# A change to a kernel

A Trainium2 kernel in Tile for eight cores. Each change is traced through the code before it is run; then its result is given, and at the end why.

## The inputs

From the reference program:

~~~python
kernel_name = 'mk_recurrent_d1_jaxref_r8_fec977'
~~~

The reference program's inputs, by name, type and shape, before any split over the cores:

~~~text
L0_attn_x: bfloat16 [1, 2048, 128]
L0_attn_Wq: bfloat16 [128, 128]
L0_attn_Wk: bfloat16 [128, 128]
L0_attn_Wv: bfloat16 [128, 128]
L0_attn_Wo: bfloat16 [128, 128]
L0_attn_gamma: bfloat16 [128]
L0_attn_beta: bfloat16 [128]
L0_ffn_ln1_w: bfloat16 [128]
L0_ffn_ln2_w: bfloat16 [128]
L0_ffn_Wq: bfloat16 [128, 128]
L0_ffn_bq: bfloat16 [128]
L0_ffn_Wk: bfloat16 [128, 32]
L0_ffn_bk: bfloat16 [32]
L0_ffn_Wv: bfloat16 [128, 32]
L0_ffn_bv: bfloat16 [32]
L0_ffn_qn_w: bfloat16 [8]
L0_ffn_kn_w: bfloat16 [8]
L0_ffn_Wg: bfloat16 [8, 8]
L0_ffn_bg: bfloat16 [8]
L0_ffn_Wo: bfloat16 [128, 128]
L0_ffn_bo: bfloat16 [128]
L0_ffn_Wr: bfloat16 [128, 8]
L0_ffn_br: bfloat16 [8]
L0_ffn_W1: bfloat16 [8, 128, 512]
L0_ffn_b1: bfloat16 [8, 512]
L0_ffn_W2: bfloat16 [8, 256, 128]
L0_ffn_b2: bfloat16 [8, 128]
~~~

## The kernel

This version passes the check below. Parts that the changes do not touch are left out, as marked.

~~~python
import numpy as np
import ml_dtypes
import concourse.bass as bass
from concourse import mybir
from contextlib import ExitStack
F32 = mybir.dt.float32
BF16 = mybir.dt.bfloat16
I32 = mybir.dt.int32
U32 = mybir.dt.uint32
ALU = mybir.AluOpType
ACTF = mybir.ActivationFunctionType
AX = mybir.AxisListType
ET = mybir.EngineType
SC = float(1.0 / np.sqrt(8.0))
BIG = 3.0e38
GUARD = 60.0
VORD = [0, 1, 15, 2, 14, 3, 13, 4, 12, 5, 11, 6, 10, 7, 9, 8]
VPOS = {kt: i for i, kt in enumerate(VORD)}
NA = 4
def input_shard_spec():
    return {}
def _tables():
    p = np.arange(128)
    r = p % 32
    cm = np.zeros((128, 8), np.float32)
    cm[:, 0] = r // 8 == 0
    cm[:, 1] = r // 8 == 1
    cm[:, 2] = (r == 16) | (r == 17)
    iota8 = np.broadcast_to(np.arange(8, dtype=np.float32), (128, 8))
    bones = (p[:, None] // 8 == p[None, :] // 8).astype(np.float32) * (r[:, None] < 16)
    hm16 = (p[:, None] // 8 == np.arange(16)[None, :]).astype(np.float32)
    ident = np.eye(128, dtype=np.float32)
    cf = np.concatenate([cm, iota8, hm16, ident], 1).astype(np.float32)
    inv = 1.0 / 10000.0 ** (np.arange(0, 8, 2, dtype=np.float32) / 8)
    t = np.arange(2048, dtype=np.float32)
    fr = np.outer(t, inv.astype(np.float32)).astype(np.float32)
    cos, sin = np.cos(fr).astype(np.float32), np.sin(fr).astype(np.float32)
    cos8 = np.concatenate([cos, cos], 1)
    sin8 = np.concatenate([-sin, sin], 1)
    rep = (p[None, :] % 8 == np.arange(8)[:, None]).astype(np.float32)
    pc = np.zeros((8, 128, 84), np.float32)
    for c in range(8):
        for e in range(2):
            tt = 8 * (128 * e + p) + c
            pc[c, :, 8 * e : 8 * e + 8] = cos8[tt]
            pc[c, :, 16 + 8 * e : 24 + 8 * e] = sin8[tt]
            tt = 256 * c + 128 * e + p
            pc[c, :, 48 + 8 * e : 56 + 8 * e] = cos8[tt]
            pc[c, :, 64 + 8 * e : 72 + 8 * e] = sin8[tt]
        pc[c, :, 80] = c
        pc[c, :, 32:48] = p[:, None] <= 8 * np.arange(16)[None, :] + c
    return cf, ident, rep, pc, bones
def _pack(units):
    full = [b for u in units for b in u if b["w"] * b["U"] == 512]
    half = [b for u in units for b in u if b["w"] * b["U"] == 256]
    ch = []
    rest = {0: 0, 1: 4, 2: 2}[len(full) % 3]
    while len(full) > rest:
        ch.append(full[:3])
        full = full[3:]
    while full:
        ch.append(full[:2] + half[:1])
        full, half = full[2:], half[1:]
    while half:
        n = 3 if len(half) == 3 else 2
        ch.append(half[:n])
        half = half[n:]
    return ch
def _paired(nk, t0, q0, U):
    W = 16 * nk
    units = []
    for k in range(nk // 2 + 1):
        w = W if 2 * k < nk else W // 2
        pieces = [(t0 + k, q0 + 16 * k, W - 16 * k, 0, True)]
        if 0 < 2 * k < nk:
            pieces.append((t0 + nk - k, q0 + W - 16 * k, 16 * k, W - 16 * k, True))
        units.append([dict(u=(t0, k), g=g, U=U, w=w, pieces=pieces) for g in range(4)])
    return units
def seg_chunks(kind):
    if kind == "A":
        return _pack(_paired(16, 0, 0, 2))
    if kind == "F0":
        return _pack(_paired(8, 0, 0, 4))
    units = [[dict(u=(0, k), g=g, U=4, w=128, pieces=[(k, 128, 128, 0, False)]) for g in range(4)] for k in range(8)]
    return _pack(units + _paired(8, 8, 128, 4))
class _Streamed:
    def __init__(self, eng):
        self.eng, self.cols = eng, 0.0
    def matmul(self, out, lhsT, rhs, **kw):
        n = 1
        for d in out.shape[1:]:
            n *= int(d)
        self.cols += n * int(lhsT.shape[0]) / 128 * (0.25 if "tile_position" in kw else 1.0)
        return self.eng.matmul(out, lhsT, rhs, **kw)
    def transpose(self, out, in_, ident):
        self.cols += int(in_.shape[0])
        return self.eng.transpose(out, in_, ident)
def kernel(tc, ins, outs):
    nc = tc.nc
    out = outs[0]
    cf_np, id_np, rep_np, pc_np, bones_np = _tables()
    bf = ml_dtypes.bfloat16
    cf_d = nc.inline_tensor(cf_np, name="cf_tab")
    id_d = nc.inline_tensor(id_np.astype(bf), name="id_tab")
    rep_d = nc.inline_tensor(rep_np.astype(bf), name="rep_tab")
    bones_d = nc.inline_tensor(bones_np.astype(bf), name="bones_tab")
    pc_d = nc.inline_tensor(pc_np, name="pc_tab")
    I = lambda n: ins["L0_" + n]
    x2 = I("attn_x")[:, :, :].rearrange("o t d -> (o t) d")
    V, S, G, PE = nc.vector, nc.scalar, nc.gpsimd, _Streamed(nc.tensor)
    with ExitStack() as st:
        cp = st.enter_context(tc.sbuf_pool(name="cp", bufs=1))
        wp = st.enter_context(tc.sbuf_pool(name="wp", bufs=2))
        pp = st.enter_context(tc.sbuf_pool(name="pp", bufs=7))
        sp = st.enter_context(tc.psum_pool(name="sp", bufs=2))
        mp = st.enter_context(tc.psum_pool(name="mp", bufs=1))
        ap_ = st.enter_context(tc.psum_pool(name="accp", bufs=1))
        st.enter_context(tc.manual_schedule(engines={ET.PE, ET.Activation, ET.DVE, ET.Pool}))
        T = lambda shape, dt, name: cp.tile(shape, dt, name=name)
        pid = nc.sync.partition_id()
        xk = T([128, 2, 128], BF16, "xk")
        xc = x2.rearrange("(c e p) d -> c p e d", c=8, p=128)
        nc.sync.dma_start(out=xk[:], in_=xc[bass.ds(pid, 1)].rearrange("o p e d -> (o p) e d"))
        xl = T([128, 2, 128], BF16, "xl")
        x8 = x2.rearrange("(e p c) d -> c p e d", c=8, p=128)
        nc.sync.dma_start(out=xl[:], in_=x8[bass.ds(pid, 1)].rearrange("o p e d -> (o p) e d"))
        pc = T([128, 84], F32, "pc")
        nc.sync.dma_start(out=pc[:], in_=pc_d[bass.ds(pid, 1)].rearrange("o p f -> (o p) f"))
        def ld(q, shape, dt, name, src):
            t = T(shape, dt, name)
            q.dma_start(out=t[:], in_=src)
            return t
        idb = ld(S, [128, 128], BF16, "idb", id_d[:, :])
        wk_ = ld(S, [128, 128], BF16, "wk_", I("attn_Wk")[:, :])
        wq_ = ld(S, [128, 128], BF16, "wq_", I("attn_Wq")[:, :])
# ... lines 136 to 141 left out
        wv_ = ld(nc.sync, [128, 128], BF16, "wv_", I("attn_Wv")[:, :])
        ln1 = ld(G, [128, 1], BF16, "ln1", I("ffn_ln1_w")[:].unsqueeze(1))
        bqkv = T([128, 192], BF16, "bqkv")
        G.dma_start(out=bqkv[:, 0:128], in_=I("ffn_bq")[:].partition_broadcast(128))
        G.dma_start(out=bqkv[:, 128:160], in_=I("ffn_bk")[:].partition_broadcast(128))
        G.dma_start(out=bqkv[:, 160:192], in_=I("ffn_bv")[:].partition_broadcast(128))
# ... lines 148 to 165 left out
        VA = T([128, 16, 16, 9], BF16, "VA")
        VF = T([128, 16, 4, 9], BF16, "VF")
# ... lines 168 to 175 left out
            def __init__(self, x, nm):
                self.x = x
                self.mv = T([128, 2, 2], F32, "mv" + nm)
                self.rs = T([128, 2], F32, "rs" + nm)
                self.r1 = T([128, 2], F32, "r1" + nm)
                self.o = T([128, 2, 128], BF16, "xn" + nm)
                self.st6 = T([128, 2, 6], F32, "st6" + nm)
                self.l5 = T([128, 2], F32, "l5" + nm)
                self.l6 = T([128, 2], F32, "l6" + nm)
            def stats(self):
                for e in range(2):
                    V.bn_stats(self.st6[:, e, :], self.x[:, e, :])
                for e in range(2):
                    V.bn_aggr(self.mv[:, e, :], self.st6[:, e, :])
            def rstd(self):
                S.activation(self.l5[:], self.mv[:, :, 1], ACTF.Ln, bias=eps5)
                S.activation(self.l6[:], self.mv[:, :, 1], ACTF.Ln, bias=eps11, scale=1.0 + 1e-6)
                S.activation(self.rs[:], self.l5[:], ACTF.Exp, scale=-0.5)
            def norm(self):
                for e in range(2):
                    V.tensor_scalar(
                        self.o[:, e, :], self.x[:, e, :], self.mv[:, e, 0:1], self.rs[:, e : e + 1],
                        ALU.subtract, ALU.mult,
                    )
                V.tensor_tensor(self.l5[:], self.l5[:], self.l6[:], ALU.subtract)
            def rms(self):
                S.activation(self.r1[:], self.l5[:], ACTF.Exp, scale=0.5)
        lk, lq = LN(xk, "k"), LN(xl, "q")
        mvl, rsl = lq.mv, lq.rs
        ps0 = sp.tile([128, 3, 512], F32, name="ps0", tag="s")
        ps1 = sp.tile([128, 3, 512], F32, name="ps1", tag="s")
        psF = mp.tile([128, 2, 192], F32, name="psF", tag="m")
        psKQ = ap_.tile([128, 512], F32, name="psKQ", tag="acc")
        def warm(n, o, fresh=True):
            for _ in range(n):
                PE.matmul(o, zb[:, 0:128], zb[:], start=fresh, stop=fresh, skip_group_check=not fresh)
        psK, psQ = ps0[:, 1, 0:256], ps0[:, 2, 0:256]
        wps = ps0[:, 0, :].bitcast(BF16)
# ... lines 214 to 219 left out
        QA = T([128, 2, 2, 256], BF16, "QA")
# ... lines 221 to 226 left out
        QF = T([128, 4, 256], BF16, "QF")
# ... lines 228 to 231 left out
        ALLG = [list(range(8))]
        flat = lambda t, p: t[:, p].rearrange("c g x -> c (g x)")
        G.memset(K1L[:, 256:260], 0.0)
        warm(4, ps1[:, 1, :])
        PE.transpose(wps[:, 0:128], wk_[:], idb[:])
        PE.transpose(wps[:, 128:256], wq_[:], idb[:])
        S.copy(wkT[:, :, :, 0:16], wps[:, 0:128].rearrange("c (g p x) -> c p g x", g=4, p=2))
        S.copy(wqT[:, :, :, 0:16], wps[:, 128:256].rearrange("c (g p x) -> c p g x", g=4, p=2))
# ... lines 240 to 246 left out
        for e in range(2):
            PE.transpose(pt[:, 128 * e : 128 * e + 128], lk.o[:, e, :], idb[:])
        V.tensor_copy(xnTk[:], pt[:, 0:256])
        PE.matmul(psK, flat(wkT, 0), xnTk[:], start=True, stop=True)
# ... lines 251 to 253 left out
        for e in range(2):
            PE.transpose(pt[:, 256 + 128 * e : 384 + 128 * e], lq.o[:, e, :], idb[:])
        S.copy(xnTq[:], pt[:, 256:512])
        V.tensor_scalar(wfs[:], wf[:], ln1[:], None, ALU.mult)
# ... lines 258 to 266 left out
        def gather(i, dst, src):
            cc.remote_dma_broadcast_einops(dst[:], src[:], remote_sem=cc.sems[i], repeat="R p f -> S p R f")
            cc.wait_inc(cc.sems[i], 16, acquire=[dst[:]])
        gather(0, K0G, K0L)
        gather(1, xnG, xnTk)
        for e in range(2):
            PE.matmul(psF[:, e, 0:128], xnTq[:, 128 * e : 128 * e + 128], wfs[:, 0:128], start=True, stop=True)
        PE.transpose(pwv, wv_[:], idb[:])
        S.copy(wvT[:].rearrange("p (h d) -> p h d", d=8), pwv.rearrange("p (d h) -> p h d", h=16))
        PE.matmul(psKQ[:, 0:256], flat(wkT, 1), xnTk[:], start=True, stop=True)
# ... lines 277 to 281 left out
        def proj(r1, cols):
            for e in range(2):
                V.scalar_tensor_tensor(
                    qkv[:, e, cols], psF[:, e, cols], r1[:, e : e + 1], bqkv[:, cols], ALU.mult, ALU.add
                )
        class Rope:
            def __init__(self, lo, hi, co):
                H = (hi - lo) // 8
                self.n = n = 2 * H * 8
                self.t1 = T([128, n], F32, f"rt1{lo}")
                self.t2 = T([128, n], F32, f"rt2{lo}")
                self.ms = T([128, 2 * H], F32, f"ms{lo}")
                self.sv = qkv[:, :, lo:hi].rearrange("p e (h d) -> p e h d", d=8)
                self.v4 = lambda t: t[:].rearrange("p (e h d) -> p e h d", e=2, d=8)
                bc = lambda a: a.rearrange("p (e d) -> p e d", e=2).unsqueeze(2).to_broadcast([128, 2, H, 8])
                self.cb, self.sb = bc(pc[:, co : co + 16]), bc(pc[:, co + 16 : co + 32])
            def rot_a(self, eng):
                t1, t2, sv, sb = self.v4(self.t1), self.v4(self.t2), self.sv, self.sb
                eng.tensor_tensor(t2[:, :, :, 0:4], sv[:, :, :, 4:8], sb[:, :, :, 0:4], ALU.mult)
                eng.tensor_tensor(t2[:, :, :, 4:8], sv[:, :, :, 0:4], sb[:, :, :, 4:8], ALU.mult)
                V.tensor_tensor(t1, sv, self.cb, ALU.mult)
            def rot_b(self, w=None):
                V.tensor_tensor(self.t1[:], self.t1[:], self.t2[:], ALU.add)
                V.tensor_tensor(self.t2[:], self.t1[:], self.t1[:], ALU.mult)
                if w is not None:
                    t1f = self.t1[:].rearrange("p (a d) -> p a d", d=8)
                    G.tensor_tensor(t1f, t1f, w[:].unsqueeze(1).to_broadcast([128, self.n // 8, 8]), ALU.mult)
                V.tensor_reduce(self.ms[:], self.t2[:].rearrange("p (a d) -> p a d", d=8), AX.X, ALU.add)
            def rms(self):
                S.activation(self.ms[:], self.ms[:], ACTF.Ln, bias=eps6, scale=0.125)
                S.activation(self.ms[:], self.ms[:], ACTF.Exp, scale=-0.5)
                return self.v4(self.t1), self.ms[:].rearrange("p (e h) -> p e h", e=2)
# ... lines 314 to 322 left out
        rq.rot_a(G)
        V.tensor_tensor(ktok[:, :, :, 0:8], k1, kms.unsqueeze(3).to_broadcast([128, 2, 4, 8]), ALU.mult)
        def q_tok():
            q1, qms = rq.v4(rq.t1), rq.ms[:].rearrange("p (e h) -> p e h", e=2)
            for e in range(2):
                V.tensor_tensor(
                    qtok[:, e, :, :, 0:8].rearrange("p j g d -> p g j d"),
                    q1[:, e].rearrange("p (g j) d -> p g j d", g=4),
                    qms[:, e].rearrange("p (g j) -> p g j", g=4).unsqueeze(3).to_broadcast([128, 4, 4, 8]),
                    ALU.mult,
                )
        def f_k():
            ps = mp.tile([128, 256], BF16, name="pkf", tag="m")
            for e in range(2):
                PE.transpose(ps[:, 128 * e : 128 * e + 128], ktok[:, e].rearrange("p g x -> p (g x)"), idb[:])
            V.tensor_copy(kfl[:], ps[:])
            gather(2, kfG, kfl)
        def f_q():
            ps = mp.tile([128, 4, 256], BF16, name="pqf", tag="m")
            for j in range(4):
                for e in range(2):
                    PE.transpose(ps[:, j, 128 * e : 128 * e + 128], qtok[:, e, j].rearrange("p g x -> p (g x)"), idb[:])
            V.tensor_copy(QF[:], ps[:])
        def f_v(half):
            ps = mp.tile([128, 8, 128], BF16, name="pvf", tag="m")
            for i in range(8):
                kt = 8 * half + i
                PE.transpose(ps[:, i, :], kfG[:, kt // 2, 128 * (kt % 2) : 128 * (kt % 2) + 128], idb[:])
            V.tensor_copy(
                VF[:, 8 * half : 8 * half + 8], ps[:].rearrange("p k (g x) -> p k g x", g=4)[:, :, :, 8:17]
            )
        def a_v(b, pool=mp, tag="m"):
            ps = pool.tile([128, 4, 128], F32, name="pva", tag=tag)
            for i in range(4):
                kt = VORD[4 * b + i]
                PE.matmul(ps[:, i, :], xnG[:, kt // 2, 128 * (kt % 2) : 128 * (kt % 2) + 128], wvT[:], start=True, stop=True)
            V.tensor_copy(VA[:, 4 * b : 4 * b + 4, :, 0:8], ps[:].rearrange("p k (h d) -> p k h d", d=8))
        col = lambda n, name: ld(nc.sync, [128, 1], BF16, name, I(n)[:].unsqueeze(1))
        bones = ld(nc.sync, [128, 128], BF16, "bones", bones_d[:, :])
        wo_ = ld(nc.sync, [128, 128], BF16, "wo_", I("attn_Wo")[:, :])
# ... lines 363 to 367 left out
        nc.sync.dma_start(out=wg9[:, 0:8], in_=I("ffn_Wg")[:, :])
        nc.sync.dma_start(out=wg9[:, 8:9], in_=I("ffn_bg")[:].unsqueeze(1))
        wof = ld(nc.sync, [128, 128], BF16, "wof", I("ffn_Wo")[:, :])
        wr = ld(nc.sync, [128, 8], BF16, "wr", I("ffn_Wr")[:, :])
# ... lines 372 to 377 left out
        def big_loads():
            G.tensor_copy(w1[0:1, 0, 0:1], kfG[0:1, 7, 0:1])
            G.tensor_copy(w2[0:1, :, 0, 0], kfG[0:1, 7, 0:2])
            nc.sync.dma_start(out=w1[:], in_=I("ffn_W1")[:, :, :].rearrange("e d f -> d e f"))
            for c in range(2):
                nc.sync.dma_start(
                    out=w2[:, c], in_=I("ffn_W2")[:, 128 * c : 128 * c + 128, :].rearrange("e p d -> p e d")
                )
# ... lines 386 to 391 left out
        def prep_a():
            ps = mp.tile([128, 128], BF16, name="pwo", tag="m")
            PE.transpose(ps[:], wo_[:], idb[:])
            woS = T([128, 128], BF16, "woS")
            woT = T([128, 128], BF16, "woT")
            V.tensor_scalar(woS[:], ps[:], gam[:], None, ALU.mult)
            V.tensor_copy(woT[:], ps[:])
            betb = T([128, 128], BF16, "betb")
            G.tensor_copy(betb[:], bet[:].to_broadcast([128, 128]))
            def more():
                ps2 = mp.tile([128, 2, 128], F32, name="pwc", tag="m")
                PE.matmul(ps2[:, 0, :], onesm[:], woS[:], start=True, stop=True)
                PE.matmul(ps2[:, 1, :], betb[:], woT[:], start=True, stop=True)
                V.tensor_tensor(woC[:], woS[:], ps2[:, 0, :], ALU.subtract)
                V.tensor_copy(bW[:], ps2[:, 1, :])
            return more
        def prep_f():
            pg = mp.tile([128, 9], F32, name="pg", tag="m")
# ... lines 410 to 413 left out
            G.tensor_tensor(
                bd[:], wgr[:, 0:8].unsqueeze(1).to_broadcast([128, 16, 8]),
                hm16.unsqueeze(2).to_broadcast([128, 16, 8]), ALU.mult,
            )
            G.tensor_scalar(wrs[:], wr[:], ln2[:], None, ALU.mult)
            for e in range(2):
                G.tensor_scalar(xnb[:, e, :], xl[:, e, :], mvl[:, e, 0:1], rsl[:, e : e + 1], ALU.subtract, ALU.mult)
            G.tensor_tensor(xnb[:], xnb[:], bo[:].unsqueeze(1).to_broadcast([128, 2, 128]), ALU.add)
        OA = T([128, 2, 128], BF16, "OA")
        OF = T([128, 2, 128], F32, "OF")
        accA = T([128, 512], F32, "accA")
        chA, chF = seg_chunks("A"), [seg_chunks("F0"), seg_chunks("F1")]
        segs = [("A", 0, chA[:NA]), ("F", 0, chF[0]), ("F", 1, chF[1]), ("A", 0, chA[NA:]), ("A", 1, chA)]
        items = [(si, ch) for si, (_, _, chs) in enumerate(segs) for ch in chs]
        NI = len(items)
        seg0 = [sum(len(c) for _, _, c in segs[:i]) for i in range(len(segs) + 1)]
        Pt, pst = {}, {}
        def poff(ch, b):
            return sum(x["U"] * x["w"] for x in ch[:b])
        def scores(idx, lead=0):
            si, ch = items[idx]
            br_, p, _ = segs[si]
            if br_ == "A":
                kG, Q = (K0G if p == 0 else K1G), QA[:, p]
            else:
                kG, Q = kfG, QF[:]
            pst[idx] = ps = sp.tile([128, 3, 512], F32, name="ps", tag="s")
            warm(lead, ps[:, 0, :])
            todo = []
            for b, bk in enumerate(ch):
                rows = slice(32 * bk["g"], 32 * bk["g"] + 32)
                U, w = bk["U"], bk["w"]
                pv = ps[:, b, 0 : U * w].rearrange("p (u c) -> p u c", u=U)
                for i, (kt, q0, n, off, _) in enumerate(bk["pieces"]):
                    todo.append((i, pv[:, :, off : off + n], rows, kt, q0, n))
            for _, o, rows, kt, q0, n in sorted(todo, key=lambda x: x[0]):
# ... lines 450 to 453 left out
        def expo(idx):
            si, ch = items[idx]
            ps = pst.pop(idx)
            Pt[idx] = P = pp.tile([128, 1536], BF16, name="P", tag="P")
            tot = poff(ch, len(ch))
            if all(bk["U"] * bk["w"] == 256 for bk in ch):
                iv, ov = ps[:, 0 : len(ch), 0:256], P[:, 0:tot].rearrange("p (b c) -> p b c", c=256)
            else:
                iv, ov = ps[:].rearrange("p b c -> p (b c)")[:, 0:tot], P[:, 0:tot]
            S.activation(ov, iv, ACTF.Exp, scale=SC)
        def masks(idx):
            ch = items[idx][1]
            P = Pt[idx]
            b0 = 0
            while b0 < len(ch):
                b1_ = b0
                while b1_ < len(ch) and ch[b1_]["u"] == ch[b0]["u"]:
                    b1_ += 1
                bk = ch[b0]
                nu = (b1_ - b0) * bk["U"]
                v = P[:, poff(ch, b0) : poff(ch, b1_)].rearrange("p (u c) -> p u c", c=bk["w"])
                for _, _, _, off, diag in bk["pieces"]:
                    if diag:
                        vv = v[:, :, off : off + 16]
                        V.scalar_tensor_tensor(
                            vv, vv, BIG, mask[:].unsqueeze(1).to_broadcast([128, nu, 16]), ALU.min, ALU.mult
                        )
                b0 = b1_
        units = []
        for si, (_, _, chs) in enumerate(segs):
            by = {}
            for ci, ch in enumerate(chs):
                for b, bk in enumerate(ch):
                    by.setdefault(bk["u"], []).append((seg0[si] + ci, b))
            for k in sorted(by, key=lambda x: max(by[x])):
                units.append((max(t[0] for t in by[k]), si, by[k]))
        acc_of = {}
        def av(ui):
            _, si, blocks = units[ui]
            br_, p, _ = segs[si]
            if si not in acc_of:
                acc_of[si] = ap_.tile([128, 512], F32, name="acc", tag="acc")
                PE.matmul(acc_of[si][:], zb[:, 0:128], zb[:], start=True, stop=False, skip_group_check=True)
            a2 = acc_of[si][:].rearrange("p (u c) -> p u c", u=2 if br_ == "A" else 4)
            qb = 0 if br_ == "A" else 128 * p
            last = ui + 1 == len(units) or units[ui + 1][1] != si
            work = []
            for it, b in blocks:
                ch = items[it][1]
                bk = ch[b]
                g, U, w = bk["g"], bk["U"], bk["w"]
                o = poff(ch, b)
                pv = Pt[it][:, o : o + U * w].rearrange("p (u c) -> p u c", u=U)
                for i, (kt, q0, n, off, _) in enumerate(bk["pieces"]):
                    v = pv[:, :, off : off + n]
                    dst = a2[32 * g : 32 * g + 9, :, q0 - qb : q0 - qb + n]
                    if br_ == "F":
                        work.append((i, 0, dst, VF[:, kt, g, :], v, g))
                    else:
                        for u in range(2):
                            lhs = VA[:, VPOS[kt], 4 * g + 2 * p + u, :]
                            work.append((i, u, dst[:, u], lhs, v[:, u], g))
            work.sort(key=lambda x: (x[0], x[1]))
            for i, (_, _, o, l, r, g) in enumerate(work):
                PE.matmul(
                    o, l, r, start=False, stop=last and i == len(work) - 1,
                    skip_group_check=True, tile_position=(0, 32 * g),
                )
        def finish(si):
            br_, p, _ = segs[si]
            acc = acc_of[si]
            if si == 0:
                V.tensor_copy(accA[:], acc[:])
                return []
            dt_, idn = (F32, idf) if br_ == "F" else (BF16, idb[:])
            ot = wp.tile([128, 512], dt_, name="ot" + br_, tag="ot" + br_)
            if si == 3:
                V.tensor_tensor(ot[:], acc[:], accA[:], ALU.add)
            elif si == 4:
                S.copy(ot[:, 0:256], acc[:, 0:256])
                V.tensor_copy(ot[:, 256:512], acc[:, 256:512])
            else:
                V.tensor_copy(ot[:], acc[:])
            def trans():
                po = mp.tile([128, 4, 4, 32], dt_, name="po", tag="m")
                for i in range(4):
                    PE.transpose(
                        po[:, i].rearrange("p g r -> p (g r)"), ot[:, 128 * i : 128 * i + 128], idn,
                    )
                rc = wp.tile([128, 4, 4], F32, name="rc", tag="rc")
                V.reciprocal(rc[:], po[:, :, :, 8])
                if br_ == "A":
                    Ov = OA[:].rearrange("p e (g j d) -> p e g j d", g=4, d=8)
                    for jj in range(2):
                        V.tensor_tensor(
                            Ov[:, :, :, 2 * p + jj, :], po[:, 2 * jj : 2 * jj + 2, :, 0:8],
                            rc[:, 2 * jj : 2 * jj + 2].unsqueeze(3).to_broadcast([128, 2, 4, 8]), ALU.mult,
                        )
                else:
                    V.tensor_tensor(
                        OF[:, p].rearrange("p (g j d) -> p j g d", g=4, d=8), po[:, :, :, 0:8],
                        rc[:].unsqueeze(3).to_broadcast([128, 4, 4, 8]), ALU.mult,
                    )
            return [trans]
# ... lines 558 to 564 left out
        def guard_sqk():
            G.tensor_tensor(sqk[:, 0, :], K0L[:], K0L[:], ALU.mult)
            G.tensor_tensor(sqk[:, 1, :], K1L[:, 0:256], K1L[:, 0:256], ALU.mult)
        def guard_sqq():
            G.tensor_tensor(sqq[:], QA[:, :, 0, :], QA[:, :, 1, :], ALU.add)
            G.tensor_tensor(sqq[:], sqq[:], sqq[:], ALU.mult)
        def guard_k():
            ps = mp.tile([128, 2, 256], F32, name="pgk", tag="m")
            PE.matmul(ps[:].rearrange("p a b -> p (a b)"), bones[:], sqk[:].rearrange("p a b -> p (a b)"),
                      start=True, stop=True)
            V.tensor_reduce(kn2[:], ps[:], AX.X, ALU.max)
            V.tensor_copy(K1L[:, 256:258], kn2[:])
            gather(3, K1G, K1L)
            exch.close()
        def guard_q():
            ps = mp.tile([128, 2, 256], F32, name="pgq", tag="m")
            PE.matmul(ps[:].rearrange("p a b -> p (a b)"), bones[:], sqq[:].rearrange("p a b -> p (a b)"),
                      start=True, stop=True)
            V.tensor_reduce(qn2[:], ps[:], AX.X, ALU.max)
            G.memset(onec[:], 1.0)
        def guard_flag():
# ... lines 586 to 594 left out
            def total():
                ps = mp.tile([1, 4], F32, name="pfl", tag="m")
                PE.matmul(ps[:, 0:3], onec[:], viol[:], start=True, stop=True)
                fl = T([1, 1], F32, "fl")
                V.tensor_reduce(fl[:], ps[:, 0:3], AX.X, ALU.add)
                V.tensor_copy(flag[:], fl[:])
            return total
        def replay(c, ui):
# ... lines 603 to 611 left out
            KC = T([128, 4, 2048], BF16, "KC")
            QC = T([128, 8, 256], BF16, "QC")
            for i, kG in enumerate((K0G, K1G, kfG, kfG)):
                S.copy(KC[:, i, :].rearrange("p (r f) -> p r f", r=8), kG[:, :, 0:256])
            V.tensor_copy(QC[:, 0:4, :], QA[:].rearrange("p a b q -> p (a b) q"))
# ... lines 617 to 624 left out
            with tc.For_i(0, 8, 1) as it_:
                V.tensor_copy(Qi[:], QC[:, bass.ds(it_, 1), :].rearrange("p o f -> p (o f)"))
                S.copy(Ki[:], KC[:, bass.ds(it_ // 2, 1), :].rearrange("p o f -> p (o f)"))
                for e in range(2):
                    for g in range(4):
                        rows = slice(32 * g, 32 * g + 32)
                        for kb in range(2 * e + 2):
                            ps = mp.tile([128, 512], F32, name="pmx", tag="m")
                            diag = kb >= 2 * e
                            PE.matmul(
                                ps[:], Qi[rows, 128 * e : 128 * e + 128], Ki[rows, 512 * kb : 512 * kb + 512],
                                start=True, stop=not diag,
                            )
                            if diag:
                                PE.matmul(
                                    ps[:], idb[:], mmk[:, 512 * (kb - 2 * e) : 512 * (kb - 2 * e) + 512],
                                    start=False, stop=True,
                                )
# ... lines 643 to 647 left out
                ps = mp.tile([128, 256], BF16, name="pmt", tag="m")
                for e in range(2):
                    PE.transpose(ps[:, 128 * e : 128 * e + 128], mt[:, e].rearrange("p g x -> p (g x)"), idb[:])
                V.tensor_tensor(QC[:, bass.ds(it_, 1), :].rearrange("p o f -> p (o f)"), Qi[:], ps[:], ALU.add)
            V.tensor_copy(QA[:].rearrange("p a b q -> p (a b) q"), QC[:, 0:4, :])
            V.tensor_copy(QF[:], QC[:, 4:8, :])
            acc = acc_of[1]
            VC = T([128, 16, 4, 2, 9], BF16, "VC")
            V.memset(VC[:], 0.0)
            for kt in sorted({pc_[0] for ch in segs[0][2] for bk in ch for pc_ in bk["pieces"]}):
                V.tensor_copy(
                    VC[:, kt], VA[:, VPOS[kt]].rearrange("p (g j u) x -> p g j u x", g=4, j=2)[:, :, 0]
# ... lines 660 to 665 left out
            for br_ in "AF":
                nA = br_ == "A"
                nq, nu = (256, 2) if nA else (128, 4)
                PE.matmul(acc[:], zb[:, 0:128], zb[:], start=True, stop=False, skip_group_check=True)
                with tc.For_i(0, 16 if nA else 8, 1) as kt:
                    S.copy(Kt[:], KC[:, 0 if nA else 2, bass.ds(kt * 128, 128)])
                    if nA:
                        V.tensor_copy(Vt[:], VC[:, bass.ds(kt, 1)].rearrange("p o g u x -> p (o g) u x"))
                    else:
                        V.tensor_copy(Vt[:, :, 0, :], VF[:, bass.ds(kt, 1)].rearrange("p o g x -> p (o g) x"))
                    V.tensor_copy(tq[:], tcol[:, bass.ds(kt, 1)])
                    V.tensor_scalar(mk[:], qidx[:], tq[:], None, ALU.is_ge)
                    for g in range(4):
                        rows = slice(32 * g, 32 * g + 32)
                        ps = mp.tile([128, 512], F32, name="prq", tag="m")
                        PE.matmul(
                            ps[:].rearrange("p (u q) -> p u q", u=nu), Kt[rows, :],
                            QA[rows, 0, :, :] if nA else QF[rows, :, 0:128], start=True, stop=True,
                        )
                        S.activation(Pq[:], ps[:], ACTF.Exp, scale=SC)
                        pv = Pq[:].rearrange("p (u q) -> p u q", u=nu)
                        V.scalar_tensor_tensor(
                            pv, pv, BIG, mk[:, 0:nq].unsqueeze(1).to_broadcast([128, nu, nq]), ALU.min, ALU.mult
                        )
                        for u in range(2 if nA else 1):
                            sl = slice(256 * u, 256 * u + 256) if nA else slice(0, 512)
                            PE.matmul(
                                acc[32 * g : 32 * g + 9, sl], Vt[:, g, u, :], Pq[:, sl], start=False, stop=False,
# ... lines 694 to 697 left out
            def bank(idx, b, out_ap):
                bk = items[idx][1][b]
                rows = slice(32 * bk["g"], 32 * bk["g"] + 32)
                pv = out_ap.rearrange("p (u c) -> p u c", u=bk["U"])
                for kt, q0, n, off, _ in bk["pieces"]:
                    PE.matmul(
                        pv[:, :, off : off + n], kfG[rows, kt // 2, 128 * (kt % 2) : 128 * (kt % 2) + 128],
                        QF[rows, :, q0 : q0 + n], start=True, stop=True,
                    )
            for idx in range(seg0[2], c + 2):
                ch = items[idx][1]
                for b, bk in enumerate(ch):
                    w = bk["U"] * bk["w"]
                    ps = mp.tile([128, 512], F32, name="prp", tag="m")
                    bank(idx, b, ps[:, 0:w])
                    S.activation(Pt[idx][:, poff(ch, b) : poff(ch, b) + w], ps[:, 0:w], ACTF.Exp, scale=SC)
                if idx <= c:
                    masks(idx)
            for idx in sorted(pst):
                for b, bk in enumerate(items[idx][1]):
                    bank(idx, b, pst[idx][:, b, 0 : bk["U"] * bk["w"]])
        def guard(c, ui):
            f = nc.values_load(flag[0:1, 0:1])
            with tc.If(f > 0):
                replay(c, ui)
        g_sb = T([128, 2, 128], F32, "g_sb")
        xb = T([128, 2, 128], F32, "xb")
        def post(e):
            L = {}
            W = lambda shape, dt, name: wp.tile(shape, dt, name=name, tag=name)
            def gate_t():
                ps = mp.tile([128, 128], F32, name="pT", tag="m")
                PE.transpose(ps[:], OF[:, e, :], idf)
                L["oTb"] = oTb = W([128, 128], BF16, "oTb")
                L["oT"] = oT = W([128, 128], F32, "oT")
                V.tensor_copy(oTb[:], ps[:])
                V.tensor_copy(oT[:], ps[:])
            def gate():
                ps = mp.tile([128, 128], F32, name="pgt", tag="m")
                PE.matmul(ps[:], bd[:].rearrange("p h d -> p (h d)"), L["oTb"][:], start=True, stop=True)
                L["eg"] = eg = W([128, 128], F32, "eg")
                S.activation(eg[:], ps[:], ACTF.Exp, bias=nbg[:], scale=-1.0)
            def gate2():
                eg = L["eg"]
                V.tensor_scalar(eg[:], eg[:], 1.0, None, ALU.add)
                V.reciprocal(eg[:], eg[:])
                go = W([128, 128], F32, "go")
                V.tensor_tensor(go[:], L["oT"][:], eg[:], ALU.mult)
                L["gh"] = gh = W([128, 128], BF16, "gh")
                L["gl"] = gl = W([128, 128], BF16, "gl")
                V.tensor_copy(gh[:], go[:])
                V.tensor_tensor(gl[:], go[:], gh[:], ALU.subtract)
            def wo():
                ps = mp.tile([128, 128], F32, name="pw", tag="m")
                PE.matmul(ps[:], L["gh"][:], wof[:], start=True, stop=False)
                PE.matmul(ps[:], L["gl"][:], wof[:], start=False, stop=True)
                L["xr"] = xr = W([128, 128], F32, "xr")
                V.tensor_tensor(xr[:], ps[:], xnb[:, e, :], ALU.add)
                sq = W([128, 128], F32, "sq2")
                V.tensor_tensor(sq[:], xr[:], xr[:], ALU.mult)
                L["rs2"] = ms2 = W([128, 1], F32, "ms2")
                V.tensor_reduce(ms2[:], sq[:], AX.X, ALU.add)
            def wo2():
                ms2, xr = L["rs2"], L["xr"]
                S.activation(ms2[:], ms2[:], ACTF.Ln, bias=eps6, scale=1.0 / 128)
                S.activation(ms2[:], ms2[:], ACTF.Exp, scale=-0.5)
                L["h2b"] = h2b = W([128, 128], BF16, "h2b")
                G.tensor_scalar(h2b[:], xr[:], ms2[:], None, ALU.mult)
            def xr_t():
                ps = mp.tile([128, 128], F32, name="pxr", tag="m")
                PE.transpose(ps[:], L["xr"][:], idf)
                L["xrT"] = xrT = W([128, 128], F32, "xrT")
                V.tensor_copy(xrT[:], ps[:])
            def router():
                ps = mp.tile([128, 8], F32, name="plg", tag="m")
                PE.matmul(ps[:], L["xrT"][:], wrs[:], start=True, stop=True)
                lg = W([128, 8], F32, "lg")
                mx = W([128, 8], F32, "mx")
                mi = W([128, 8], U32, "mi")
                mf = W([128, 1], F32, "mf")
                L["oh"] = oh = W([128, 8], BF16, "oh")
                L["ohf"] = ohf = W([128, 8], F32, "ohf")
                V.scalar_tensor_tensor(lg[:], ps[:], L["rs2"][:], br[:], ALU.mult, ALU.add)
                V.max(mx[:], lg[:])
                V.max_index(mi[:], mx[:], lg[:])
                V.tensor_copy(mf[:], mi[:, 0:1])
                V.tensor_scalar(oh[:], iota8, mf[:], None, ALU.is_equal)
                V.tensor_scalar(ohf[:], iota8, mf[:], None, ALU.is_equal)
                L["D"] = D = W([128, 8, 128], BF16, "D")
                V.tensor_tensor(
                    D[:], idb[:].unsqueeze(1).to_broadcast([128, 8, 128]),
                    oh[:].unsqueeze(2).to_broadcast([128, 8, 128]), ALU.mult,
                )
                L["hm"] = W([128, 8, 128], BF16, "hm")
            def oh_t():
                ps = mp.tile([8, 128], BF16, name="poh", tag="m")
                PE.transpose(ps[:], L["oh"][:], idb[:])
                L["ohT"] = ohT = W([8, 128], BF16, "ohT")
                V.tensor_copy(ohT[:], ps[:])
            def hm(h):
                def f():
                    ps = mp.tile([128, 512], F32, name="phm", tag="m")
                    PE.matmul(
                        ps[:], L["h2b"][:], L["D"][:, 4 * h : 4 * h + 4, :].rearrange("p a b -> p (a b)"),
                        start=True, stop=True,
                    )
                    V.tensor_scalar(
                        L["hm"][:, 4 * h : 4 * h + 4, :].rearrange("p a b -> p (a b)"), ps[:], ln2[:], None, ALU.mult
                    )
                return f
            def u(exs):
                def f():
                    if exs[0] == 0:
                        L["pu"] = mp.tile([128, 512], F32, name="pu", tag="m")
                        PE.matmul(L["pu"][:], L["ohT"][:], b1[:], start=True, stop=False)
                    ps = L["pu"]
                    for ex in exs:
                        PE.matmul(ps[:], L["hm"][:, ex, :], w1[:, ex, :], start=False, stop=ex == 7)
                    if exs[-1] == 7:
                        e2 = W([128, 256], F32, "e2")
                        S.activation(e2[:], ps[:, 256:512], ACTF.Exp, scale=-1.0)
                        L["e2"] = e2
                return f
            def act2():
                e2 = L["e2"]
                V.tensor_scalar(e2[:], e2[:], 1.0, None, ALU.add)
                L["act"] = act = W([128, 256], BF16, "actt")
                V.reciprocal(e2[:], e2[:])
                V.tensor_tensor(act[:], L["pu"][:, 0:256], e2[:], ALU.mult)
            def act_t():
                pb = mp.tile([128, 512], F32, name="pat", tag="m")
                ps = pb[:, 0:128].bitcast(BF16)
                for c in range(2):
                    PE.transpose(ps[:, 128 * c : 128 * c + 128], L["act"][:, 128 * c : 128 * c + 128], idb[:])
                PE.matmul(pb[:, 128:256], L["ohT"][:], b2[:], start=True, stop=True)
                L["aT"] = aT = W([128, 256], BF16, "aT")
                V.tensor_copy(aT[:], ps)
                V.tensor_tensor(L["xr"][:], pb[:, 128:256], L["xr"][:], ALU.add)
            def y(h):
                def f():
                    ps = mp.tile([128, 4, 128], F32, name="py", tag="m")
                    for c in range(2):
                        PE.matmul(
                            ps[:].rearrange("p a b -> p (a b)"), L["aT"][:, 128 * c : 128 * c + 128],
                            w2[:, c, 4 * h : 4 * h + 4, :].rearrange("p a b -> p (a b)"), start=c == 0, stop=c == 1,
                        )
                    acc_ = [L["xr"]]
                    if h == 0:
                        L["yt"] = W([128, 128], F32, "yt")
                    acc_.append(L["yt"])
                    for i in range(4):
                        t, oh_ = acc_[i % 2], L["ohf"][:, 4 * h + i : 4 * h + i + 1]
                        if h == 0 and i == 1:
                            V.tensor_scalar(t[:], ps[:, i, :], oh_, None, ALU.mult)
                        else:
                            V.scalar_tensor_tensor(t[:], ps[:, i, :], oh_, t[:], ALU.mult, ALU.add)
                    if h == 1:
                        V.tensor_tensor(L["xr"][:], L["xr"][:], L["yt"][:], ALU.add)
                return f
            def silu1():
                S.activation(g_sb[:, e, :], L["xr"][:], ACTF.Exp, scale=-1.0)
            def silu2():
                z, g = L["xr"][:], g_sb[:, e, :]
                V.tensor_scalar(g, g, 1.0, None, ALU.add)
                V.reciprocal(g, g)
                V.tensor_tensor(g, z, g, ALU.mult)
                G.tensor_tensor(xb[:, e, :], g, bW[:], ALU.mult)
                G.tensor_tensor(xb[:, e, :], xb[:, e, :], xl[:, e, :], ALU.add)
            return [
                (2, gate_t), (3, gate), (4, gate2), (5, wo), (6, wo2), (6, xr_t), (7, router), (8, oh_t),
                (9, hm(0)), (10, hm(1)), (11, u([0, 1, 2])), (12, u([3, 4, 5])), (13, u([6, 7])),
                (14, act2), (16, act_t), (17, y(0)), (19 - e, y(1)), (20 - e, silu1), (21 - e, silu2),
            ]
        br_of = lambda si: segs[si][0]
        every = [T([128, 8, 128], BF16, f"every{e}") for e in range(2)]
        final = ExitStack()
        fin = []
        def open_final():
            fin.append(
                final.enter_context(
                    tc.collective(replica_groups=ALLG, shared_outs=[every[0][:], every[1][:]], sems=2)
                )
            )
        fill = {}
        add = lambda c, *fs: fill.setdefault(c, []).extend(fs)
        more = []
        add(0, f_q, guard_sqq)
        add(1, guard_k)
        add(2, lambda: f_v(0))
        add(3, lambda: f_v(1), big_loads)
        add(4, lambda: a_v(2))
        add(5, guard_q)
        add(6, prep_f)
        add(7, lambda: a_v(3))
        add(8, lambda: more.append(prep_a()))
        add(9, lambda: more[-1]())
        add(7, lambda: more.append(guard_flag()))
        add(10, lambda: more[0]())
        add(NA + 10, open_final)
        STREAM = 1600
        ui = 0
        lead = 2
        scores(0)
        scores(1)
        expo(0)
        guard_sqk()
        rq.rot_b(qkw)
        rq.rms()
        warm(2, mp.tile([128, 512], F32, name="wm", tag="m")[:])
        f_k()
        expo(1)
        warm(2, ap_.tile([128, 512], F32, name="wa", tag="acc")[:])
        a_v(0)
        a_v(1, ap_, "acc")
        q_tok()
        for c in range(NI + 1):
            PE.cols = 0.0 if lead == 0 else -512.0 * lead
            if c < NI:
                masks(c)
            if 0 < c < NI - 1:
                expo(c + 1)
            if c + 2 < NI:
                scores(c + 2, lead)
            for f in fill.get(c, []):
                f()
            while ui < len(units) and units[ui][0] <= c - 1:
                av(ui)
                si = units[ui][1]
                ui += 1
                if ui < len(units) and units[ui][1] != si:
                    if si == 1:
                        guard(c, ui)
                    for f in finish(si):
                        add(45 if si == 3 else c + 1, f)
                    if br_of(si) == "F":
                        for d, f in post(segs[si][1]):
                            add(c + 1 + d, f)
            lead = max(0, int((STREAM - PE.cols + 511) // 512))
            if ui < len(units) and units[ui][1] in acc_of:
                warm(lead, acc_of[units[ui][1]][:], fresh=False)
                lead = 0
        for c in sorted(fill):
            if c > NI:
                for f in fill[c]:
                    f()
        for f in finish(len(segs) - 1):
            f()
        st6a = wp.tile([128, 2, 6], F32, name="st6a", tag="st6")
        mva = T([128, 2, 2], F32, "mva")
        rsa = T([128, 2], F32, "rsa")
        res = [T([128, 128], BF16, f"res{e}") for e in range(2)]
        cf_ = fin[0]
        OT = T([128, 2, 128], BF16, "OT")
        tg = T([128, 2, 128], F32, "tg")
        pO = sp.tile([128, 3, 512], F32, name="pO", tag="s")
        pt = pO[:, 0, 0:128].bitcast(BF16).rearrange("p (e t) -> p e t", e=2)
        for e in range(2):
            PE.transpose(pt[:, e, :], OA[:, e, :], idb[:])
            S.copy(OT[:, e, :], pt[:, e, :])
            PE.matmul(pO[:, 1 + e, 0:128], OT[:, e, :], woC[:], start=True, stop=True)
            V.bn_stats(st6a[:, e, :], OA[:, e, :])
            V.bn_aggr(mva[:, e, :], st6a[:, e, :])
        S.activation(rsa[:], mva[:, :, 1], ACTF.Ln, bias=eps5)
        S.activation(rsa[:], rsa[:], ACTF.Exp, scale=-0.5)
        for e in range(2):
            V.scalar_tensor_tensor(
                tg[:, e, :], pO[:, 1 + e, 0:128], rsa[:, e : e + 1], g_sb[:, e, :], ALU.mult, ALU.mult
            )
            V.tensor_tensor(res[e][:], tg[:, e, :], xb[:, e, :], ALU.add)
        ov = out[:, :, :].rearrange("o (e p r) d -> e (o p) r d", e=2, p=128)
        for e in range(2):
            cf_.remote_dma_broadcast_einops(
                every[e][:], res[e][:], remote_sem=cf_.sems[e], repeat="R p f -> S p R f"
            )
        for e in range(2):
            cf_.wait_inc(cf_.sems[e], 16, acquire=[every[e][:]])
        final.close()
        for e in range(2):
            (nc.sync if e == 0 else nc.scalar).dma_start(out=ov[e], in_=every[e][:])
~~~

## The check

Each version is built for the chip and then run in the instruction-level simulator with its race detector on. The run must end, and the outputs must be finite and agree with the reference within bounds. A version can fail by a data race, a semaphore race, a deadlock, NaN or inf, wrong values, a read of memory that it has not written, or a refusal by the build. The simulator fills memory that was never written with NaN and refuses most reads of bytes that still belong to an earlier tile. Tile gives a tile its slot at its first write; tiles of one tag take their slots in the order in which the code first writes them, while other ready work may be reordered; a deadlock over slots is found when the kernel is built.

## Change 1, to the kernel above

~~~diff
--- before.py
+++ after.py
@@ -58,6 +58,10 @@
     while len(full) > rest:
         ch.append(full[:3])
         full = full[3:]
+    if not full and len(half) == 4 and len(ch) > 15:
+        full = ch.pop(-2) + ch.pop()
+        ch += [full[:2] + half[:1], full[2:4] + half[1:2], full[4:5] + half[2:3], full[5:] + half[3:]]
+        full, half = [], []
     while full:
         ch.append(full[:2] + half[:1])
         full, half = full[2:], half[1:]
@@ -784,10 +788,11 @@
                 V.tensor_scalar(oh[:], iota8, mf[:], None, ALU.is_equal)
                 V.tensor_scalar(ohf[:], iota8, mf[:], None, ALU.is_equal)
                 L["D"] = D = W([128, 8, 128], BF16, "D")
-                V.tensor_tensor(
-                    D[:], idb[:].unsqueeze(1).to_broadcast([128, 8, 128]),
-                    oh[:].unsqueeze(2).to_broadcast([128, 8, 128]), ALU.mult,
-                )
+                for q, eng in enumerate((V, G)):
+                    eng.tensor_tensor(
+                        D[:, 4 * q : 4 * q + 4], idb[:].unsqueeze(1).to_broadcast([128, 4, 128]),
+                        oh[:, 4 * q : 4 * q + 4].unsqueeze(2).to_broadcast([128, 4, 128]), ALU.mult,
+                    )
                 L["hm"] = W([128, 8, 128], BF16, "hm")
             def oh_t():
                 ps = mp.tile([8, 128], BF16, name="poh", tag="m")
@@ -822,8 +827,11 @@
                 e2 = L["e2"]
                 V.tensor_scalar(e2[:], e2[:], 1.0, None, ALU.add)
                 L["act"] = act = W([128, 256], BF16, "actt")
-                V.reciprocal(e2[:], e2[:])
-                V.tensor_tensor(act[:], L["pu"][:, 0:256], e2[:], ALU.mult)
+                V.reciprocal(e2[:, 0:128], e2[:, 0:128])
+            def act3():
+                e2 = L["e2"]
+                V.reciprocal(e2[:, 128:256], e2[:, 128:256])
+                V.tensor_tensor(L["act"][:], L["pu"][:, 0:256], e2[:], ALU.mult)
             def act_t():
                 pb = mp.tile([128, 512], F32, name="pat", tag="m")
                 ps = pb[:, 0:128].bitcast(BF16)
@@ -863,10 +871,11 @@
                 V.tensor_tensor(g, z, g, ALU.mult)
                 G.tensor_tensor(xb[:, e, :], g, bW[:], ALU.mult)
                 G.tensor_tensor(xb[:, e, :], xb[:, e, :], xl[:, e, :], ALU.add)
+            late = 0 if e else 2
             return [
                 (2, gate_t), (3, gate), (4, gate2), (5, wo), (6, wo2), (6, xr_t), (7, router), (8, oh_t),
-                (9, hm(0)), (10, hm(1)), (11, u([0, 1, 2])), (12, u([3, 4, 5])), (13, u([6, 7])),
-                (14, act2), (16, act_t), (17, y(0)), (19 - e, y(1)), (20 - e, silu1), (21 - e, silu2),
+                (9, hm(0)), (10, hm(1)), (11, u([0, 1, 2, 3])), (12, u([4, 5, 6, 7])), (13, act2), (14, act3),
+                (15, act_t), (16, y(0)), (17 + late, y(1)), (18 + late, silu1), (19 + late, silu2),
             ]
         br_of = lambda si: segs[si][0]
         every = [T([128, 8, 128], BF16, f"every{e}") for e in range(2)]
@@ -928,7 +937,7 @@
                     if si == 1:
                         guard(c, ui)
                     for f in finish(si):
-                        add(45 if si == 3 else c + 1, f)
+                        add(44 if si == 3 else c + 1, f)
                     if br_of(si) == "F":
                         for d, f in post(segs[si][1]):
                             add(c + 1 + d, f)
~~~

### Trace

1. The hunks, in order.
 - `_pack`: a new branch rebuilds the last two full chunks together with four half blocks. It touches chunk lists, hence `P` offsets, `ps` banks (tag "s") and unit ends.
 - `router`: `D` is written in two halves, by V and by G.
 - `act2` is split. `act3` takes the second reciprocal half and the product into `L["act"]`.
 - `post`'s schedule: `u` runs in two calls instead of three, and later steps move. This concerns PSUM tag "m".
 - `trans` of segment 3 goes from iteration 45 to 44, also tag "m".

2. For which kinds does the branch run?
 - "A": `_paired(16, 0, 0, 2)` gives units k=0..7 of 512 columns and k=8 of 256, so 32 full and 4 half. 32 % 3 = 2 leaves `full` with 2, and `not full` is false.
 - "F0": 16 full, 4 half, rest 4. False again.
 - "F1": 8·4 + 4·4 = 48 full, 4 half, rest 0, `ch` of 16. 16 > 15, so it fires here only.

3. F1 by hand. In `ch.pop(-2) + ch.pop()` the left operand is evaluated first: chunk 14, then the remaining last one, chunk 15. The order is kept: k2g2, k2g3, k3g0, k3g1, k3g2, k3g3 of the paired part. The new chunks are [k2g2, k2g3, k4g0], [k3g0, k3g1, k4g1], [k3g2, k4g2] and [k3g3, k4g3]. All six full and four half blocks appear once. The count is 14 + 4 = 18; the old one was 16 + 2 = 18. `full, half = [], []` makes both later loops skip. F0 is 4 + 2 + 1 = 7 chunks, so NI = 4 + 7 + 18 + 8 + 12 = 49 and `seg0` is 0, 4, 11, 29, 37, 49 as before.

4. Does `expo` read unwritten PSUM in a mixed chunk? For [k3g2, k4g2], `tot` is 512 + 256 = 768. The flat view of `ps` covers all of bank 0 and columns 0..255 of bank 1. k3 has pieces of 80 and 48 columns at offsets 0 and 80, times U=4, filling 512; k4 has one piece of 64, times 4, filling 256. The half block is last in every new chunk, so the flat view has no hole. `poff` gives 512 for it, matching the write. Some `scores` lines are left out, but each block has its own bank through `ps[:, b, ...]`, so two blocks of g=1 in one chunk do not share a bank.

5. `masks` groups neighbours with equal `u`. In [k2g2, k2g3, k4g0] it makes a group with w=128 and nu=8, then one with w=64 and nu=4. The slices are 1024 and 256 long and divide evenly.

6. Are `P` tiles held too long? k4 now needs local chunks 14..17 and ends at 17, so `av` runs at local iteration 18, that is c=29. That iteration's `expo(c + 1)` has already created local chunk 19. Chunks 14 to 19 are six tiles, and `pp` has 7 slots. Chunk 14's slot is first wanted by chunk 21, at c=31, after the reads. k3 ends at (28, 0) and k4 at (28, 1), so both run at c=29 in order, and `last` still falls on k4. Segment 2 finishes at c=29 as before.

7. Could `replay` or `guard` see the new chunks? Segment 1 ends at chunk 10, so `guard` runs at c=11 and touches chunks 11 and 12, with 13 in `pst`. Those are F1's first chunks, which are unchanged. Left-out lines of `replay` are not needed for this.

8. `D`: G reads `idb` and `oh` and writes `D[:, 4:8]`, all SBUF tiles starting at partition 0. The Trainium skill's PSUM page bars GpSimd only from PSUM, so the operands are legal. `oh` is written by V earlier in `router`. `hm(0)` reads `D[:, 0:4]` and `hm(1)` reads `D[:, 4:8]`; Tile tracks both writers and places the G-to-PE wait. The instruction before it in `post` on G is `h2b`, which needs only earlier V and S work, so no cycle arises. Tag "D" has two slots for two tiles, hence no reuse. The values are products with 0 or 1.

9. `u([0, 1, 2, 3])` allocates `pu` and starts the bank; `u([4, 5, 6, 7])` stops at ex == 7 and writes `e2`. `act2` adds 1 and inverts columns 0..127; `act3` inverts 128..255, then reads all 256 and `pu`. Each column is inverted once. `L["act"]` is created in `act2`, first written in `act3`, and read in `act_t` afterwards.

10. Does another tag "m" tile come between `pu`'s first write and its last read? There is one slot, so that would put a waiting write ahead of the read it needs.
 - e=0, base 12: `u` at 23 and 24, `act2` 25, `act3` 26, `act_t` 27, `y(0)` 28, `y(1)` 31. Segment 2's `trans` at 30 finds `y(0)`'s tile fully read inside its own closure. Nothing else is filled at 23..26.
 - e=1, base 30: `u` at 41 and 42, `act2` 43, `act3` 44, `act_t` 45. Segment 3's `trans` also lands at 44. Is it before `act3`? `act3` was appended at c=29, `trans` at c=37 (chunk 36 plus 1), and `fill` lists keep append order. So `act3` reads `pu` first, then `po` is written.

11. Tail for e=1: `y(0)` 46, `y(1)` 47, `silu1` 48, `silu2` 49. The loop is `range(NI + 1)`, so 49 is run; the post-loop pass takes only c > 49, so nothing is skipped or run twice. `g_sb` and `xb` are complete before the final reads. For e=0, `late` = 2 gives 31, 32 and 33, the old times. Segment 3's `trans` at 44 still follows its `ot` at 37, and `OA` is read only after the loop.

12. Weighing. No step left a fault. The riskiest new access is `po` taking the single "m" slot in the iteration where `act3` still reads `pu`; it closes on `add(44 if si == 3 else c + 1, f)` being appended at c=37, after `act3` at c=29. Next is k4's hold on four `P` tiles, closed by `bufs=7`. The expectation is that the version passes; the remaining doubt lies in the omitted `scores` lines.

Verdict before the run: it passes the check (chance of passing: 92 in 100).

### Result

The version passed the check.

## Why change 1 passed

A near version read memory that it had not written, or went out of bounds:

~~~text
concourse.bass_interp.WorkerFailure: Worker process crashed during simulation: 1 (exit code 1), 2 (exit code 1), 3 (exit code 1), 4 (exit code 1), 5 (exit code 1), 6 (exit code 1), 7 (exit code 1), 8 (exit code 1)
Worker 1 raised RuntimeError: Attempt to read data for psum tensor ps_1219 (id: 101) accessed memory that's potentially conflicting with
- ps_1139 (line 444, id: 95)
(The other workers' errors are in this exception's `raised`, and on stderr.)
~~~

From that version to this one:

~~~diff
--- before.py
+++ after.py
@@ -60,6 +60,6 @@
         full = full[3:]
     if not full and len(half) == 4 and len(ch) > 15:
-        full = ch.pop()
-        ch += [full[:1] + half[:1], full[1:2] + half[1:2], full[2:] + half[2:]]
+        full = ch.pop(-2) + ch.pop()
+        ch += [full[:2] + half[:1], full[2:4] + half[1:2], full[4:5] + half[2:3], full[5:] + half[3:]]
         full, half = [], []
     while full:
~~~

The easiest place to break is `expo`. Unless every block of a chunk has 256 columns, it reads `ps[:].rearrange("p b c -> p (b c)")[:, 0:tot]`, a run without gaps, while `scores` starts each block in its own 512-column bank through `ps[:, b, 0 : U * w]`. The code therefore sets the rule: a chunk with a full block may hold one half block only, and last.

The new line keeps it. It cuts six full and four half blocks into [2 full, 1 half], [2, 1], [1, 1], [1, 1], so `tot` is 1280, 1280, 768, 768, and each run ends where the half block ends.

The near version ended with `full[2:] + half[2:]`: one full block and two halves. There `tot` is 512 + 256 + 256 = 1024. The flat read takes all of bank 1, where only columns 0..255 were written, and never reaches bank 2, which holds the second half block. `warm` fills bank 0 only. Columns 256..511 of bank 1 still belonged to an earlier tile of tag "s", which fits the refused read of `ps_1219` over `ps_1139`. The message names no instruction; in the printed code the only reader of a `ps` tile of tag "s" is the Exp activation in `expo`.

On a chip. No chip run of this version is shown, and a pass in the simulator leaves that open.

The trace in hindsight. Step 4 decided it: it asked whether the flat view in `expo` meets a hole, computed 512 + 256 = 768 for [k3g2, k4g2], and closed on the half block being last in every new chunk. Step 3's block list supplies the other need, one half per chunk. Recounted: 48 full and 4 half blocks, 18 chunks, NI = 49, `P` chunks 14 to 19 within 7 slots, `act3` appended at c=29 before `trans` at c=37. Step 4's doubt about the left-out `scores` lines, repeated in step 12, is settled for the simulator by the pass.

To carry over. When blocks of different width are repacked into chunks, compare where each block is written (here at a bank start) with the gapless run that the reader takes, for every new mix, and check that any short block is single and last.
